# A change to a kernel

A Trainium2 kernel in raw Bass. Each change is traced through the code before it is run; then its result is given, and at the end why.

## The inputs

From the reference program:

~~~python
kernel_name = 'mk_seq_preln_d1_jaxref_r8_e61fa3'
~~~

The reference program's inputs, by name, type and shape:

~~~text
L0_attn_chunk: float32 [16, 512, 128]
L0_attn_Wq: float32 [128, 128]
L0_attn_bq: float32 [128]
L0_attn_Wk: float32 [128, 128]
L0_attn_bk: float32 [128]
L0_attn_Wv: float32 [128, 128]
L0_attn_bv: float32 [128]
L0_attn_Wo: float32 [128, 128]
L0_attn_bo: float32 [128]
L0_ffn_gate_w: float32 [8, 128]
L0_ffn_gate_b: float32 [8]
L0_ffn_w1: float32 [8, 256, 128]
L0_ffn_b1: float32 [8, 256]
L0_ffn_w3: float32 [8, 256, 128]
L0_ffn_b3: float32 [8, 256]
L0_ffn_w2: float32 [8, 128, 128]
L0_ffn_b2: float32 [8, 128]
L0_ffn_sw1: float32 [256, 128]
L0_ffn_sb1: float32 [256]
L0_ffn_sw3: float32 [256, 128]
L0_ffn_sb3: float32 [256]
L0_ffn_sw2: float32 [128, 128]
L0_ffn_sb2: float32 [128]
~~~

## The kernel

This version passes the check below.

~~~python
from contextlib import ExitStack
import concourse.bass as bass
from concourse import mybir
F32 = mybir.dt.float32
F32R = mybir.dt.float32r
ACT = mybir.ActivationFunctionType
ALU = mybir.AluOpType
AX_X = mybir.AxisListType.X
P = 128
D = 128
TOK = 512
CH = TOK // P
NR = 8
NE = NR + 1
LIMIT = 7.0
LN_EPS = 1e-5
DEN_EPS = 1e-6
ROUTE_STEPS = 7
LN_STEPS = 4
E_EXP = 6
C_BUP, C_BQ, C_BK, C_BV, C_SB2, N_COL = 0, 4 * NE, 4 * NE + 1, 4 * NE + 2, 4 * NE + 3, 4 * NE + 4
def block_kernel(nc, x_in, w_up, w_down, attn_w, cols, rows, gate_w, b2rows, out):
    NB = x_in.shape[0] // TOK
    x_b = x_in.rearrange("(b c p) d -> b p c d", c=CH, p=P)
    out_b = out.rearrange("(b c p) d -> b p c d", c=CH, p=P)
    cw_dram = nc.dram_tensor("cw_dram", [2, NR, TOK], F32, kind="Internal").ap()
    with ExitStack() as ctx:
        def sb(name, shape, dt=F32):
            return ctx.enter_context(nc.sbuf_tensor(name, shape, dt))
        def bank(name):
            return ctx.enter_context(nc.psum_tensor(name, [P, TOK], F32))
        def sem(name):
            return ctx.enter_context(nc.semaphore(name))
        up_f32 = sb("up_f32", [P, NE, 4, P])
        down_f32 = sb("down_f32", [P, NE, D])
        up_hi, up_lo = sb("up_hi", [P, NE, 4, P], F32R), sb("up_lo", [P, NE, 4, P], F32R)
        down_hi, down_lo = sb("down_hi", [P, NE, D], F32R), sb("down_lo", [P, NE, D], F32R)
        attn_sb = sb("attn_sb", [P, 4, P])
        wov = sb("wov", [P, D])
        bvo = sb("bvo", [P, D])
        bv_wide = sb("bv_wide", [P, P])
        col = sb("col", [P, N_COL])
        row = sb("row", [P, D + NR])
        gate_f32 = sb("gate_f32", [P, NR])
        gate_split = sb("gate_split", [P, 2, NR], F32R)
        b2_sb = sb("b2_sb", [NR, D])
        ident = sb("ident", [P, P])
        causal = sb("causal", [P, P])
        earlier = sb("earlier", [P, NR, NR])
        minus_half = sb("minus_half", [P, CH])
        x_sb = [sb(f"x_sb{i}", [P, CH, D]) for i in range(2)]
        stats1, mv1 = sb("stats1", [P, CH, 6]), sb("mv1", [P, 6, CH])
        stats2, mv2 = sb("stats2", [P, CH, 6]), sb("mv2", [P, 6, CH])
        var1, rstd1, shift1 = sb("var1", [P, CH]), sb("rstd1", [P, CH]), sb("shift1", [P, CH])
        var2, rstd2, shift2 = sb("var2", [P, CH]), sb("rstd2", [P, CH]), sb("shift2", [P, CH])
        xn = sb("xn", [P, CH, D])
        xnT = sb("xnT", [P, TOK])
        q_exp, q_relu, qf = sb("q_exp", [P, TOK]), sb("q_relu", [P, TOK]), sb("qf", [P, TOK])
        k_exp, k_relu, kf = sb("k_exp", [P, TOK]), sb("k_relu", [P, TOK]), sb("kf", [P, TOK])
        v1 = sb("v1", [P, CH, D + 1])
        a_diag = sb("a_diag", [P, CH, P])
        a_off = sb("a_off", [P, 6, P])
        x_bo = sb("x_bo", [P, CH, D])
        den, rden = sb("den", [P, CH]), sb("rden", [P, CH])
        y_sb = [sb(f"y_sb{i}", [P, CH, D]) for i in range(4)]
        yn = sb("yn", [P, CH, D])
        ynT_hi = [sb(f"ynT_hi{i}", [P, TOK], F32R) for i in range(2)]
        ynT_lo = [sb(f"ynT_lo{i}", [P, TOK], F32R) for i in range(2)]
        r_log = sb("r_log", [P, CH, NR])
        r_max, r_lg, r_ex = sb("r_max", [P, CH]), sb("r_lg", [P, CH, NR]), sb("r_ex", [P, CH, NR])
        r_sum, r_inv, r_sc = sb("r_sum", [P, CH]), sb("r_inv", [P, CH]), sb("r_sc", [P, CH, NR])
        r_b = sb("r_b", [P, CH, NR])
        r_gt, r_eq = sb("r_gt", [P, CH, NR, NR]), sb("r_eq", [P, CH, NR, NR])
        r_tie, r_before = sb("r_tie", [P, CH, NR, NR]), sb("r_before", [P, CH, NR, NR])
        r_place = sb("r_place", [P, CH, NR])
        r_cw = sb("r_cw", [P, CH, NR])
        cwT = [sb(f"cwT{i}", [NR, TOK]) for i in range(2)]
        cw_wide = sb("cw_wide", [P, NR, TOK])
        h3_sb = [[sb(f"h3_sb{i}{h}", [P, TOK]) for h in "gl"] for i in range(2)]
        gate_act = [sb(f"gate_act{i}", [P, TOK]) for i in range(2)]
        lin = [sb(f"lin{i}", [P, TOK]) for i in range(2)]
        glu = [sb(f"glu{i}", [P, TOK]) for i in range(2)]
        glu_w = [sb(f"glu_w{i}", [P, TOK]) for i in range(2)]
        act = [sb(f"act{i}", [P, TOK]) for i in range(2)]
        act_hi = [sb(f"act_hi{i}", [P, TOK], F32R) for i in range(2)]
        act_lo = [sb(f"act_lo{i}", [P, TOK], F32R) for i in range(2)]
        ffT = sb("ffT", [P, TOK])
        o_sb = [sb(f"o_sb{i}", [P, CH, D]) for i in range(2)]
        h_bank = [bank(f"h_bank{k}") for k in range(4)]
        ff_bank = bank("ff_bank")
        misc_bank = bank("misc_bank")
        at_bank = [bank(f"at_bank{k}") for k in range(2)]
        w_loaded = [sem(f"w_loaded{e}") for e in range(NE)]
        c_loaded, aw_loaded = sem("c_loaded"), sem("aw_loaded")
        x_loaded = [sem("x_loaded0"), sem("x_loaded1")]
        o_stored = [sem("o_stored0"), sem("o_stored1")]
        pool_const, dve_const = sem("pool_const"), sem("dve_const")
        w_hi_done, w_lo_done = sem("w_hi_done"), sem("w_lo_done")
        wov_mm, wov_ready = sem("wov_mm"), sem("wov_ready")
        ln1_step, ln2_step, route_step, den_step = (sem("ln1_step"), sem("ln2_step"),
                                                    sem("route_step"), sem("den_step"))
        rstd1_done, rstd2_done = sem("rstd1_done"), sem("rstd2_done")
        xn_ready, t1_done, xnT_ready = sem("xn_ready"), sem("t1_done"), sem("xnT_ready")
        q_mm, k_mm, v_mm = sem("q_mm"), sem("k_mm"), sem("v_mm")
        q_read, k_read = sem("q_read"), sem("k_read")
        qk_ready, v_ready = sem("qk_ready"), sem("v_ready")
        diag_mm, off_mm, off2_mm = sem("diag_mm"), sem("off_mm"), sem("off2_mm")
        diag_ready, off_ready, off2_ready = sem("diag_ready"), sem("off_ready"), sem("off2_ready")
        xbo_ready, num_mm, y_ready = sem("xbo_ready"), sem("num_mm"), sem("y_ready")
        yn_ready, t2_done = sem("yn_ready"), sem("t2_done")
        ynT_hi_ready, ynT_lo_ready = sem("ynT_hi_ready"), sem("ynT_lo_ready")
        gate_mm, lg_ready, ex_ready = sem("gate_mm"), sem("lg_ready"), sem("ex_ready")
        biased_ready, compared = sem("biased_ready"), sem("compared")
        order_step, before_ready = sem("order_step"), sem("before_ready")
        cw_ready, cwT_mm, cwT_ready = sem("cw_ready"), sem("cwT_mm"), sem("cwT_ready")
        h_ready, h3_copied, h_used = sem("h_ready"), sem("h3_copied"), sem("h_used")
        ga_ready, lin_ready, glu_ready = sem("ga_ready"), sem("lin_ready"), sem("glu_ready")
        cw_written, gluw_ready = sem("cw_written"), sem("gluw_ready")
        cw_loaded = [sem(f"cw_loaded{e}") for e in range(NR)]
        act_ready, act_hi_ready, act_lo_ready = sem("act_ready"), sem("act_hi_ready"), sem("act_lo_ready")
        down_done, ff_copied = sem("down_done"), sem("ff_copied")
        ffo_mm, o_ready = sem("ffo_mm"), sem("o_ready")
        OFF = [(0, 1), (0, 2), (0, 3), (2, 3), (1, 2), (1, 3)]
        def walk(eng, body):
            body(-2, 2, -1, False, False, False, True)
            body(-1, 3, -1, False, False, True, True)
            body(0, 0, 0, True, False, True, True)
            with eng.Fori(0, (NB - 4) // 4) as i:
                for j in range(1, 5):
                    body(4 * i + j, j % 4, 2 * i + j // 2, True, True, True, True)
            body(NB - 3, 1, (NB - 3) // 2, True, True, True, True)
            body(NB - 2, 2, (NB - 2) // 2, True, True, True, False)
            body(NB - 1, 3, (NB - 1) // 2, True, True, False, False)
            body(NB, 0, NB // 2, False, True, False, False)
        ROUTE_AT = {(6, 2): 0, (6, 3): 1, (6, 4): 4, (7, 4): 2, (8, 1): 3}
        block = ctx.enter_context(nc.Block())
        @block.sync
        def _(sp):
            sp.dma_start(x_sb[0][:], x_b[0]).then_inc(x_loaded[0], 16)
            sp.dma_start(col[:], cols).then_inc(c_loaded, 16)
            sp.dma_start(attn_sb[:], attn_w).then_inc(aw_loaded, 16)
            sp.dma_start(row[:], rows).then_inc(c_loaded, 16)
            sp.dma_start(gate_f32[:], gate_w).then_inc(c_loaded, 16)
            sp.dma_start(b2_sb[:], b2rows).then_inc(c_loaded, 16)
            sp.dma_start(x_sb[1][:], x_b[1]).then_inc(x_loaded[1], 16)
            for e in range(NE):
                sp.dma_start(up_f32[:, e], w_up[:, e]).then_inc(w_loaded[e], 16)
                sp.dma_start(down_f32[:, e], w_down[:, e]).then_inc(w_loaded[e], 16)
            def body(n, q, h, ff, old, late, early):
                par = q % 2
                if ff:
                    sp.wait_ge(cwT_ready, n + 1)
                    sp.dma_start(cw_dram[par], cwT[par][:]).then_inc(cw_written, 16)
                    sp.wait_ge(cw_written, 16 * n + 16)
                    for e in range(NR):
                        if not (isinstance(n, int) and n == 0):
                            sp.wait_ge(gluw_ready, NR * n - NR + e + 1)
                        sp.dma_start(cw_wide[:, e], cw_dram[par, e:e + 1].broadcast_to([P, TOK])).then_inc(cw_loaded[e], 16)
                if early and not (isinstance(n, int) and (n < -1 or n + 3 >= NB)):
                    sp.wait_ge(xbo_ready, n + 2)
                    sp.wait_ge(xn_ready, n + 2)
                    sp.dma_start(x_sb[1 - par][:], x_b[n + 3]).then_inc(x_loaded[1 - par], 16)
                if old:
                    sp.wait_ge(o_ready, n)
                    sp.dma_start(out_b[n - 1], o_sb[1 - par][:]).then_inc(o_stored[1 - par], 16)
            walk(sp, body)
            for i in range(2):
                sp.wait_ge(o_stored[i], 16 * (NB // 2))
        @block.scalar
        def _(act_e):
            def split_hi(e):
                act_e.wait_ge(w_loaded[e], 32)
                act_e.activation(up_hi[:, e], up_f32[:, e], ACT.Copy).then_inc(w_hi_done, 1)
                act_e.activation(down_hi[:, e], down_f32[:, e], ACT.Copy).then_inc(w_hi_done, 1)
            def normalize(dst, src, rstd, shift, ready):
                for c in range(CH):
                    i = act_e.activation(dst[:, c], src[:, c], ACT.Identity, bias=shift[:, c:c + 1],
                                         scale=rstd[:, c:c + 1])
                i.then_inc(ready, 1)
            act_e.wait_ge(wov_mm, 1)
            act_e.activation(wov[:], at_bank[1][:, 0:D], ACT.Copy).then_inc(wov_ready, 1)
            act_e.activation(bvo[:], at_bank[1][:, D:2 * D], ACT.Copy).then_inc(wov_ready, 1)
            def body(n, q, h, ff, old, late, early):
                par = q % 2
                m = n + 1
                for e in range(NE):
                    u, r = 9 * n + e, (par + e) % 2
                    if ff:
                        act_e.wait_ge(h_ready, 4 * u + 1)
                        act_e.activation(h3_sb[r][0][:], h_bank[0][:], ACT.Identity,
                                         bias=col[:, 4 * e:4 * e + 1]).then_inc(h3_copied, 1)
                    if early and e == 8:
                        act_e.wait_ge(off_mm, m + 2)
                        if late:
                            act_e.wait_ge(num_mm, 2 * m + 2)
                        act_e.activation(a_off[:, 0:4], at_bank[1][:].rearrange("p (k t) -> p k t", t=P),
                                         ACT.Copy).then_inc(off_ready, 1)
                    if late and e == 0:
                        act_e.wait_ge(off2_mm, m + 1)
                        act_e.activation(a_off[:, 4:6], at_bank[0][:, 0:2 * P].rearrange("p (k t) -> p k t", t=P),
                                         ACT.Copy).then_inc(off2_ready, 1)
                    if late and e == 4:
                        act_e.wait_ge(t2_done, m + 1)
                        act_e.activation(ynT_hi[1 - par][:], at_bank[1][:], ACT.Copy).then_inc(ynT_hi_ready, 1)
                    if late and e == 3:
                        act_e.wait_ge(rstd2_done, 2 * m + 2)
                        if not (isinstance(m, int) and m < 1):
                            act_e.wait_ge(t2_done, m)
                        normalize(yn, y_sb[(q + 1) % 4], rstd2, shift2, yn_ready)
                    if early and e == 3:
                        act_e.wait_ge(t1_done, m + 2)
                        if late:
                            act_e.wait_ge(v_mm, m + 1)
                        act_e.activation(xnT[:], at_bank[0][:], ACT.Copy).then_inc(xnT_ready, 1)
                    if ff:
                        act_e.wait_ge(h_ready, 4 * u + 3)
                        act_e.activation(h3_sb[r][1][:], h_bank[2][:], ACT.Identity,
                                         bias=col[:, 4 * e + 2:4 * e + 3]).then_inc(h3_copied, 1)
                    if late and e == 6:
                        act_e.wait_ge(lg_ready, m + 1)
                        act_e.activation(r_ex[:], r_lg[:], ACT.Exp).then_inc(ex_ready, 1)
                    if early and e == 6:
                        act_e.activation(q_exp[:], at_bank[1][:], ACT.Exp,
                                         bias=col[:, C_BQ:C_BQ + 1]).then_inc(q_read, 1)
                        act_e.activation(k_exp[:], at_bank[0][:], ACT.Exp,
                                         bias=col[:, C_BK:C_BK + 1]).then_inc(k_read, 1)
                    if ff and e == 0:
                        act_e.wait_ge(cwT_mm, n + 1)
                        act_e.activation(cwT[par][:], misc_bank[0:NR, :], ACT.Copy).then_inc(cwT_ready, 1)
                    if ff and e > 0 and e != E_EXP or old and e == 0:
                        act_e.wait_ge(act_ready, u)
                        if not (isinstance(u, int) and u < 3):
                            act_e.wait_ge(down_done, u - 2)
                        act_e.activation(act_hi[1 - r][:], act[1 - r][:], ACT.Copy).then_inc(act_hi_ready, 1)
                    if ff:
                        act_e.wait_ge(ga_ready, u + 1)
                        act_e.activation(glu[r][:], gate_act[r][:],
                                         ACT.Gelu_apprx_sigmoid).then_inc(glu_ready, 1)
                    if old and e == 1:
                        act_e.wait_ge(down_done, NE * n)
                        act_e.activation(ffT[:], ff_bank[:], ACT.Identity,
                                         bias=col[:, C_SB2:C_SB2 + 1]).then_inc(ff_copied, 1)
                    if early and e == 0:
                        act_e.wait_ge(rstd1_done, 2 * m + 4)
                        if late:
                            act_e.wait_ge(t1_done, m + 1)
                        normalize(xn, x_sb[par], rstd1, shift1, xn_ready)
                    if early and e == 5:
                        act_e.wait_ge(k_mm, m + 2)
                        if late:
                            act_e.wait_ge(qk_ready, 2 * m + 2)
                        act_e.activation(q_relu[:], at_bank[1][:], ACT.Relu,
                                         bias=col[:, C_BQ:C_BQ + 1]).then_inc(q_read, 1)
                        act_e.activation(k_relu[:], at_bank[0][:], ACT.Relu,
                                         bias=col[:, C_BK:C_BK + 1]).then_inc(k_read, 1)
                    if isinstance(n, int) and n == -1:
                        split_hi(e)
            walk(act_e, body)
        @block.vector
        def _(dve):
            def chunk_bc(small):
                return small.unsqueeze(2).to_broadcast([P, CH, NR])
            def norm_stats(src, stats, mv, var, step, m, used):
                for c in range(CH):
                    i = dve.bn_stats(stats[:, c], src[:, c])
                i.then_inc(step, 1)
                if not (isinstance(m, int) and m < 1):
                    dve.wait_ge(used, 2 * m)
                dve.wait_ge(step, LN_STEPS * m + 1)
                dve.tensor_tensor(mv[:, 0], stats[:, :, 1], stats[:, :, 4], ALU.add)
                dve.tensor_tensor(mv[:, 1], stats[:, :, 1], stats[:, :, 4], ALU.subtract)
                dve.tensor_tensor(mv[:, 2], stats[:, :, 2], stats[:, :, 5], ALU.add).then_inc(step, 1)
                dve.wait_ge(step, LN_STEPS * m + 2)
                dve.tensor_scalar(mv[:, 3], mv[:, 0], -0.5, None, ALU.mult)
                dve.tensor_scalar(mv[:, 5], mv[:, 2], 1.0 / D, LN_EPS, ALU.mult, ALU.add)
                dve.scalar_tensor_tensor(mv[:, 4], mv[:, 1], 0.25, mv[:, 1], ALU.mult, ALU.mult).then_inc(step, 1)
                dve.wait_ge(step, LN_STEPS * m + 3)
                dve.tensor_tensor(var[:], mv[:, 4], mv[:, 5], ALU.add).then_inc(step, 1)
            def routing_scores(m):
                dve.wait_ge(gate_mm, m + 1)
                lg = misc_bank[:, 0:2 * CH * NR].rearrange("p (c k r) -> p c k r", k=2, r=NR)
                dve.tensor_copy(r_lg[:], lg[:, :, 1]).then_inc(route_step, 1)
                dve.wait_ge(route_step, ROUTE_STEPS * m + 1)
                dve.tensor_tensor(r_log[:], lg[:, :, 0], r_lg[:], ALU.add).then_inc(route_step, 1)
                dve.wait_ge(route_step, ROUTE_STEPS * m + 2)
                dve.reduce_max(r_max[:], r_log[:], AX_X).then_inc(route_step, 1)
                dve.wait_ge(route_step, ROUTE_STEPS * m + 3)
                dve.tensor_tensor(r_lg[:], r_log[:], chunk_bc(r_max[:]), ALU.subtract).then_inc(lg_ready, 1)
            def routing_choice(m, piece):
                def after(i):
                    dve.wait_ge(route_step, ROUTE_STEPS * m + i)
                if piece == 0:
                    dve.wait_ge(ex_ready, m + 1)
                    dve.reduce_sum(r_sum[:], r_ex[:], AX_X).then_inc(route_step, 1)
                    after(4)
                    dve.reciprocal(r_inv[:], r_sum[:]).then_inc(route_step, 1)
                if piece == 1:
                    after(5)
                    dve.tensor_tensor(r_sc[:], r_ex[:], chunk_bc(r_inv[:]), ALU.mult).then_inc(route_step, 1)
                    after(6)
                    dve.tensor_tensor(r_b[:], r_sc[:], row[:, D:D + NR].unsqueeze(1).to_broadcast([P, CH, NR]),
                                      ALU.add).then_inc(biased_ready, 1)
                if piece == 4:
                    mine = r_b[:].unsqueeze(3).to_broadcast([P, CH, NR, NR])
                    other = r_b[:].unsqueeze(2).to_broadcast([P, CH, NR, NR])
                    dve.wait_ge(biased_ready, m + 1)
                    dve.tensor_tensor(r_gt[:], other, mine, ALU.is_gt)
                    dve.tensor_tensor(r_eq[:], other, mine, ALU.is_equal).then_inc(compared, 1)
                if piece == 2:
                    dve.wait_ge(before_ready, m + 1)
                    dve.reduce_sum(r_place[:], r_before[:], AX_X).then_inc(route_step, 1)
                if piece == 3:
                    after(7)
                    dve.scalar_tensor_tensor(r_cw[:], r_place[:], 2.0, r_sc[:], ALU.is_lt, ALU.mult).then_inc(cw_ready, 1)
            def body(n, q, h, ff, old, late, early):
                par = q % 2
                m = n + 1
                ahead = not (isinstance(n, int) and n + 3 >= NB)
                y = y_sb[(q + 1) % 4]
                for e in range(NE):
                    u, r = 9 * n + e, (par + e) % 2
                    def routing(place):
                        if late and (e, place) in ROUTE_AT:
                            routing_choice(m, ROUTE_AT[e, place])
                    if early and e == 8:
                        dve.wait_ge(diag_mm, m + 2)
                        if late:
                            dve.wait_ge(num_mm, 2 * m + 2)
                        dve.tensor_tensor(a_diag[:], at_bank[0][:].rearrange("p (c t) -> p c t", t=P),
                                          causal[:].unsqueeze(1).to_broadcast([P, CH, P]), ALU.mult).then_inc(diag_ready, 1)
                    if old and e == 3:
                        dve.wait_ge(ffo_mm, n)
                        if not (isinstance(n, int) and n < 3):
                            dve.wait_ge(o_stored[1 - par], 16 * (h - (1 if par == 0 else 0)))
                        dve.tensor_tensor(o_sb[1 - par][:], misc_bank[:].rearrange("p (c d) -> p c d", d=D),
                                          y_sb[(q + 3) % 4][:], ALU.add).then_inc(o_ready, 1)
                    if late and e == 1:
                        o = [at_bank[1 - g][:, 0:2 * (D + 1)].rearrange("p (c d) -> p c d", d=D + 1) for g in range(2)]
                        for g in range(2):
                            dve.wait_ge(num_mm, 2 * m + g + 1)
                            i = dve.tensor_scalar(den[:, 2 * g:2 * g + 2], o[g][:, :, D], DEN_EPS, None, ALU.add)
                        i.then_inc(den_step, 1)
                        dve.wait_ge(den_step, 2 * m + 1)
                        dve.reciprocal(rden[:], den[:]).then_inc(den_step, 1)
                        dve.wait_ge(den_step, 2 * m + 2)
                        dve.wait_ge(xbo_ready, m + 1)
                        for c in range(CH):
                            i = dve.scalar_tensor_tensor(y[:, c], o[c // 2][:, c % 2, 0:D], rden[:, c:c + 1], x_bo[:, c],
                                                         ALU.mult, ALU.add)
                        i.then_inc(y_ready, 1)
                    if late and e == 5:
                        routing_scores(m)
                    if ahead and e == 5:
                        dve.wait_ge(x_loaded[1 - par], 16 * (h + 2 + par))
                        norm_stats(x_sb[1 - par], stats1, mv1, var1, ln1_step, m + 2, rstd1_done)
                    if early and e == 6:
                        dve.wait_ge(v_mm, m + 2)
                        if late:
                            dve.wait_ge(num_mm, 2 * m + 2)
                        dve.tensor_tensor(v1[:, :, 0:D], misc_bank[:].rearrange("p (c d) -> p c d", d=D),
                                          bvo[:].unsqueeze(1).to_broadcast([P, CH, D]), ALU.add).then_inc(v_ready, 1)
                    if ff:
                        dve.wait_ge(h3_copied, 2 * u + 1)
                        dve.wait_ge(h_ready, 4 * u + 2)
                        dve.scalar_tensor_tensor(gate_act[r][:], h_bank[1][:], col[:, 4 * e + 1:4 * e + 2],
                                                 h3_sb[r][0][:], ALU.add, ALU.mult).then_inc(h_used, 1)
                    routing(0)
                    if late and e == 4:
                        dve.wait_ge(t2_done, m + 1)
                        dve.wait_ge(ynT_hi_ready, m + 1)
                        dve.tensor_tensor(ynT_lo[1 - par][:], at_bank[1][:], ynT_hi[1 - par][:].bitcast(F32),
                                          ALU.subtract).then_inc(ynT_lo_ready, 1)
                    if ff and e > 0 or old and e == 0:
                        dve.wait_ge(lin_ready, u)
                        if e == 1:
                            dve.wait_ge(glu_ready, u)
                            if not (isinstance(u, int) and u < 3):
                                dve.wait_ge(act_lo_ready, u - 2)
                            src = glu
                        else:
                            dve.wait_ge(gluw_ready, NR * n + (e - 1 if e else 0))
                            src = glu_w
                        dve.scalar_tensor_tensor(act[1 - r][:], lin[1 - r][:], 1.0, src[1 - r][:],
                                                 ALU.add, ALU.mult).then_inc(act_ready, 1)
                    if ff and e == E_EXP:
                        dve.wait_ge(act_ready, u)
                        dve.wait_ge(act_hi_ready, u - 1)
                        if not (isinstance(u, int) and u < 3):
                            dve.wait_ge(down_done, u - 2)
                        dve.tensor_copy(act_hi[1 - r][:], act[1 - r][:]).then_inc(act_hi_ready, 1)
                    routing(1)
                    if ff:
                        dve.wait_ge(h_used, 2 * u + 1)
                        dve.tensor_scalar(gate_act[r][:], gate_act[r][:], LIMIT, None, ALU.min).then_inc(ga_ready, 1)
                    routing(2)
                    if ff:
                        dve.wait_ge(h3_copied, 2 * u + 2)
                        dve.wait_ge(h_ready, 4 * u + 4)
                        dve.scalar_tensor_tensor(lin[r][:], h_bank[3][:], col[:, 4 * e + 3:4 * e + 4],
                                                 h3_sb[r][1][:], ALU.add, ALU.mult).then_inc(h_used, 1)
                    if early and e == 6:
                        dve.wait_ge(q_read, 2 * m + 4)
                        if late:
                            dve.wait_ge(off2_mm, m + 1)
                        dve.scalar_tensor_tensor(qf[:], q_exp[:], 1.0, q_relu[:], ALU.min, ALU.add).then_inc(qk_ready, 1)
                        dve.wait_ge(k_read, 2 * m + 4)
                        dve.scalar_tensor_tensor(kf[:], k_exp[:], 1.0, k_relu[:], ALU.min, ALU.add).then_inc(qk_ready, 1)
                    routing(3)
                    if late and e == 1:
                        dve.wait_ge(y_ready, m + 1)
                        norm_stats(y, stats2, mv2, var2, ln2_step, m, rstd2_done)
                    if ff:
                        dve.wait_ge(h_used, 2 * u + 2)
                        dve.tensor_scalar(lin[r][:], lin[r][:], LIMIT, -LIMIT, ALU.min, ALU.max).then_inc(lin_ready, 1)
                    routing(4)
            dve.wait_ge(x_loaded[0], 16)
            norm_stats(x_sb[0], stats1, mv1, var1, ln1_step, 0, rstd1_done)
            dve.wait_ge(c_loaded, 64)
            dve.tensor_copy(bv_wide[:], col[:, C_BV:C_BV + 1].to_broadcast([P, P])).then_inc(dve_const, 1)
            dve.tensor_copy(gate_split[:, 0], gate_f32[:]).then_inc(dve_const, 1)
            dve.wait_ge(dve_const, 2)
            dve.tensor_tensor(gate_split[:, 1], gate_f32[:], gate_split[:, 0].bitcast(F32), ALU.subtract).then_inc(dve_const, 1)
            dve.wait_ge(pool_const, 8)
            walk(dve, body)
        @block.gpsimd
        def _(pool):
            def ones_where_zero(t, base, pattern, chan, count):
                pool.wait_ge(pool_const, count)
                pool.affine_select(out=t, in_=t, compare_op=ALU.not_equal, fill=1.0, base=base,
                                   pattern=pattern, channel_multiplier=chan).then_inc(pool_const, 1)
            pool.memset(minus_half[:], -0.5).then_inc(pool_const, 1)
            pool.memset(ident[:], 0.0).then_inc(pool_const, 1)
            pool.memset(causal[:], 1.0).then_inc(pool_const, 1)
            pool.memset(v1[:], 1.0).then_inc(pool_const, 1)
            ones_where_zero(ident[:], 0, [[-1, P]], 1, 2)
            pool.memset(earlier[:], 1.0).then_inc(pool_const, 1)
            pool.wait_ge(pool_const, 3)
            pool.affine_select(out=causal[:], in_=causal[:], compare_op=ALU.is_ge, fill=0.0, base=0,
                               pattern=[[1, P]], channel_multiplier=-1).then_inc(pool_const, 1)
            pool.wait_ge(pool_const, 6)
            pool.affine_select(out=earlier[:], in_=earlier[:], compare_op=ALU.is_ge, fill=0.0, base=-1,
                               pattern=[[1, NR], [-1, NR]], channel_multiplier=0).then_inc(pool_const, 1)
            def rsqrt(var, mv, rstd, shift, step, m, done, used):
                pool.wait_ge(step, LN_STEPS * (m + 1))
                if not (isinstance(m, int) and m < 1):
                    pool.wait_ge(used, m)
                pool.tensor_tensor(rstd[:], var[:], minus_half[:], ALU.pow).then_inc(done, 1)
                pool.wait_ge(done, 2 * m + 1)
                pool.tensor_tensor(shift[:], mv[:, 3], rstd[:], ALU.mult).then_inc(done, 1)
            def body(n, q, h, ff, old, late, early):
                par = q % 2
                ahead = not (isinstance(n, int) and n + 3 >= NB)
                m = n + 1
                for e in range(NE):
                    u, r = 9 * n + e, (par + e) % 2
                    if late and e == 2:
                        rsqrt(var2, mv2, rstd2, shift2, ln2_step, m, rstd2_done, yn_ready)
                    if isinstance(n, int) and n == -2 and e == 0:
                        rsqrt(var1, mv1, rstd1, shift1, ln1_step, 0, rstd1_done, xn_ready)
                    if ahead and e == 6:
                        rsqrt(var1, mv1, rstd1, shift1, ln1_step, m + 2, rstd1_done, xn_ready)
                    lone = isinstance(n, int) and n == NB - 1
                    if lone and e >= 2:
                        pool.wait_ge(glu_ready, u + 1)
                        pool.wait_ge(cw_loaded[e - 1], 16 * n + 16)
                        pool.tensor_tensor(glu_w[r][:], glu[r][:], cw_wide[:, e - 1], ALU.mult).then_inc(gluw_ready, 1)
                    if ff and e > 0 or old and e == 0:
                        pool.wait_ge(act_hi_ready, u)
                        pool.tensor_tensor(act_lo[1 - r][:], act[1 - r][:], act_hi[1 - r][:].bitcast(F32),
                                           ALU.subtract).then_inc(act_lo_ready, 1)
                    if ff and e >= 1 and not (lone and e >= 2):
                        pool.wait_ge(glu_ready, u + 1)
                        pool.wait_ge(cw_loaded[e - 1], 16 * n + 16)
                        pool.tensor_tensor(glu_w[r][:], glu[r][:], cw_wide[:, e - 1], ALU.mult).then_inc(gluw_ready, 1)
                    if early and e == 8:
                        if isinstance(n, int) and n == -2:
                            pool.wait_ge(c_loaded, 64)
                        if late:
                            pool.wait_ge(y_ready, m + 1)
                        pool.tensor_tensor(x_bo[:], x_sb[par][:], row[:, 0:D].unsqueeze(1).to_broadcast([P, CH, D]),
                                           ALU.add).then_inc(xbo_ready, 1)
                    if late and e == 6:
                        pool.wait_ge(compared, m + 1)
                        for c in range(CH):
                            i = pool.tensor_tensor(r_tie[:, c], r_eq[:, c], earlier[:], ALU.mult)
                        i.then_inc(order_step, 1)
                        pool.wait_ge(order_step, m + 1)
                        pool.tensor_tensor(r_before[:], r_gt[:], r_tie[:], ALU.add).then_inc(before_ready, 1)
                    if isinstance(n, int) and n == -1:
                        pool.wait_ge(w_hi_done, 2 * e + 2)
                        pool.tensor_tensor(up_lo[:, e], up_f32[:, e], up_hi[:, e].bitcast(F32), ALU.subtract).then_inc(w_lo_done, 1)
                        pool.tensor_tensor(down_lo[:, e], down_f32[:, e], down_hi[:, e].bitcast(F32), ALU.subtract).then_inc(w_lo_done, 1)
            walk(pool, body)
        @block.tensor
        def _(pe):
            def three(out_ap, w_hi, w_lo, x_hi, x_lo, start=True, stop=True):
                pe.matmul(out_ap, w_hi, x_hi, start=start, stop=False)
                pe.matmul(out_ap, w_hi, x_lo, start=False, stop=False)
                return pe.matmul(out_ap, w_lo, x_hi, start=False, stop=stop)
            def transposes(dst, src):
                for c in range(CH):
                    i = pe.transpose(dst[:, c * P:(c + 1) * P], src(c), ident[:])
                return i
            pe.wait_ge(aw_loaded, 16)
            pe.wait_ge(dve_const, 1)
            pe.matmul(at_bank[1][:, 0:D], attn_sb[:, 2], attn_sb[:, 3], start=True, stop=True)
            pe.matmul(at_bank[1][:, D:2 * D], bv_wide[:], attn_sb[:, 3], start=True, stop=True).then_inc(wov_mm, 1)
            def scores(dst, s, t):
                return pe.matmul(dst, kf[:, s * P:(s + 1) * P], qf[:, t * P:(t + 1) * P], start=True, stop=True)
            pe.wait_ge(pool_const, 5)
            def up(n, par, e):
                u = 9 * n + e
                if e == 0:
                    pe.wait_ge(ynT_hi_ready, n + 1)
                    pe.wait_ge(ynT_lo_ready, n + 1)
                if isinstance(n, int) and n == 0:
                    pe.wait_ge(w_lo_done, 2 * e + 2)
                for k in range(4):
                    if not (isinstance(u, int) and u == 0):
                        pe.wait_ge(h_used if k % 2 else h3_copied, 2 * u - 1 + k // 2)
                    three(h_bank[k][:], up_hi[:, e, k], up_lo[:, e, k], ynT_hi[par][:],
                          ynT_lo[par][:]).then_inc(h_ready, 1)
            def down(n, par, e):
                pe.wait_ge(act_lo_ready, 9 * n + e + 1)
                if e == 0:
                    if not (isinstance(n, int) and n == 0):
                        pe.wait_ge(ff_copied, n)
                    pe.wait_ge(cwT_ready, n + 1)
                    pe.matmul(ff_bank[:], b2_sb[:], cwT[par][:], start=True, stop=False)
                r = (par + e) % 2
                three(ff_bank[:], down_hi[:, e], down_lo[:, e], act_hi[r][:], act_lo[r][:],
                      start=False, stop=(e == NE - 1)).then_inc(down_done, 1)
            def batch_rows(n):
                pe.wait_ge(ff_copied, n)
                transposes(misc_bank, lambda c: ffT[:, c * P:(c + 1) * P]).then_inc(ffo_mm, 1)
            def logits(n, par):
                pe.wait_ge(ynT_lo_ready, n + 2)
                if isinstance(n, int) and n == -1:
                    pe.wait_ge(dve_const, 3)
                elif not (isinstance(n, int) and n == 0):
                    pe.wait_ge(o_ready, n)
                for c in range(CH):
                    t = slice(c * P, (c + 1) * P)
                    dst = misc_bank[:, 2 * NR * c:2 * NR * (c + 1)]
                    pe.matmul(dst, ynT_hi[1 - par][:, t], gate_split[:].rearrange("p k r -> p (k r)"), start=True, stop=False)
                    i = pe.matmul(dst[:, 0:NR], ynT_lo[1 - par][:, t], gate_split[:, 0], start=False, stop=True)
                i.then_inc(gate_mm, 1)
            def body(n, q, h, ff, old, late, early):
                par = q % 2
                m = n + 1
                for e in range(NE):
                    if ff and not (isinstance(n, int) and n == 0 and e == 0):
                        up(n, par, e)
                    if ff and e == 0:
                        pe.wait_ge(cw_ready, n + 1)
                        if not (isinstance(n, int) and n + 1 >= NB):
                            pe.wait_ge(v_ready, n + 2)
                        for c in range(CH):
                            i = pe.transpose(misc_bank[0:NR, c * P:(c + 1) * P], r_cw[:, c], ident[:])
                        i.then_inc(cwT_mm, 1)
                    if ff and e >= 2:
                        down(n, par, e - 2)
                    if old and e < 2:
                        down(n - 1, 1 - par, NE - 2 + e)
                    if late and e == 0:
                        pe.wait_ge(v_ready, m + 1)
                        pe.wait_ge(off_ready, m + 1)
                        pe.wait_ge(off2_ready, m + 1)
                        for c in range(CH):
                            dst = at_bank[1 - c // 2][:, (c % 2) * (D + 1):(c % 2 + 1) * (D + 1)]
                            for s in range(c + 1):
                                w = a_diag[:, c] if s == c else a_off[:, OFF.index((s, c))]
                                i = pe.matmul(dst, w, v1[:, s], start=(s == 0), stop=(s == c))
                            if c % 2:
                                i.then_inc(num_mm, 1)
                    if old and e == 2:
                        batch_rows(n)
                    if early and e == 2:
                        if late:
                            pe.wait_ge(y_ready, m + 1)
                        pe.wait_ge(xn_ready, m + 2)
                        transposes(at_bank[0], lambda c: xn[:, c]).then_inc(t1_done, 1)
                    if late and e == 3:
                        pe.wait_ge(yn_ready, m + 1)
                        transposes(at_bank[1], lambda c: yn[:, c]).then_inc(t2_done, 1)
                    if late and e == 4:
                        logits(n, par)
                    if early and e == 4:
                        pe.wait_ge(xnT_ready, m + 2)
                        if late:
                            pe.wait_ge(ynT_lo_ready, m + 1)
                        if isinstance(n, int) and n == -2:
                            pe.wait_ge(wov_ready, 2)
                        pe.matmul(at_bank[1][:], attn_sb[:, 0], xnT[:], start=True, stop=True).then_inc(q_mm, 1)
                        pe.matmul(at_bank[0][:], attn_sb[:, 1], xnT[:], start=True, stop=True).then_inc(k_mm, 1)
                    if early and e == 5:
                        if late:
                            pe.wait_ge(lg_ready, m + 1)
                        for c in range(CH):
                            i = pe.matmul(misc_bank[:, c * D:(c + 1) * D], xnT[:, c * P:(c + 1) * P], wov[:],
                                          start=True, stop=True)
                        i.then_inc(v_mm, 1)
                    if isinstance(n, int) and n == -1 and e == 5:
                        up(0, 0, 0)
                    if early and e == 7:
                        pe.wait_ge(qk_ready, 2 * m + 4)
                        for c in range(CH):
                            i = scores(at_bank[0][:, c * P:(c + 1) * P], c, c)
                        i.then_inc(diag_mm, 1)
                        pe.wait_ge(k_read, 2 * m + 4)
                        for k in range(4):
                            i = scores(at_bank[1][:, k * P:(k + 1) * P], *OFF[k])
                        i.then_inc(off_mm, 1)
                    if early and e == 8:
                        pe.wait_ge(diag_ready, m + 2)
                        for k in range(2):
                            i = scores(at_bank[0][:, k * P:(k + 1) * P], *OFF[4 + k])
                        i.then_inc(off2_mm, 1)
            walk(pe, body)
def kernel(**inputs):
    import numpy as _np
    import concourse.bacc as _bacc
    from concourse import mybir as _mybir
    from concourse.bass_utils import run_bass_kernel_spmd as _run
    a = {k: _np.asarray(v) for k, v in inputs.items()}
    ffn, attn = "L0_ffn_", "L0_attn_"
    x = a[attn + "chunk"]
    def up(name):
        w = _np.concatenate([a[ffn + "s" + name][None], a[ffn + name]])
        return w.reshape(w.shape[0], -1, 2, w.shape[2]).transpose(3, 0, 2, 1)
    def up_bias(name):
        b = _np.concatenate([a[ffn + "s" + name][None], a[ffn + name]])
        return b.reshape(b.shape[0], -1, 2).transpose(1, 0, 2)
    w_up = _np.stack([up("w3"), up("w1")], axis=3).reshape(128, 9, 4, 128)
    b_up = _np.stack([up_bias("b3"), up_bias("b1")], axis=3).reshape(128, 36)
    w_down = _np.concatenate([a[ffn + "sw2"][None], a[ffn + "w2"]]).transpose(2, 0, 1)
    attn_w = _np.stack([a[attn + "Wq"].T, a[attn + "Wk"].T, a[attn + "Wv"], a[attn + "Wo"].T], axis=1)
    cols = _np.concatenate([b_up] + [a[k][:, None] for k in (attn + "bq", attn + "bk", attn + "bv", ffn + "sb2")], axis=1)
    rows = _np.broadcast_to(_np.concatenate([a[attn + "bo"], a[ffn + "gate_b"]])[None], (128, 136))
    arrays = {
        "in_x": x.reshape(-1, x.shape[-1]), "in_w_up": w_up, "in_w_down": w_down, "in_attn_w": attn_w,
        "in_cols": cols, "in_rows": rows, "in_gate_w": a[ffn + "gate_w"].T,
        "in_b2rows": a[ffn + "b2"],
    }
    arrays = {k: _np.ascontiguousarray(v) for k, v in arrays.items()}
    nc = _bacc.Bacc("TRN2", target_bir_lowering=False, num_devices=1)
    args = [nc.dram_tensor(k, v.shape, _mybir.dt.from_np(v.dtype), kind="ExternalInput").ap()
            for k, v in arrays.items()]
    args.append(nc.dram_tensor("out", arrays["in_x"].shape, _mybir.dt.float32, kind="ExternalOutput").ap())
    block_kernel(nc, *args)
    r = _run(nc, [arrays], core_ids=[0])
    return r.results[0]["out"].reshape(x.shape)
~~~

## The check

Each version is built for the chip and then run in the instruction-level simulator with its race detector on. The run must end, and the outputs must be finite and agree with the reference within bounds. A version can fail by a data race, a semaphore race, a deadlock, NaN or inf, wrong values, a read of memory that it has not written, or a refusal by the build. The simulator fills memory that was never written with NaN and refuses most reads of bytes that still belong to an earlier tile.

## Change 1, to the kernel above

~~~diff
--- before.py
+++ after.py
@@ -202,12 +202,17 @@
                     if late and e == 4:
                         act_e.wait_ge(t2_done, m + 1)
                         act_e.activation(ynT_hi[1 - par][:], at_bank[1][:], ACT.Copy).then_inc(ynT_hi_ready, 1)
+                    if early and e == 3 and not ff:
+                        act_e.wait_ge(t1_done, m + 2)
+                        if late:
+                            act_e.wait_ge(v_mm, m + 1)
+                        act_e.activation(xnT[:], at_bank[0][:], ACT.Copy).then_inc(xnT_ready, 1)
                     if late and e == 3:
                         act_e.wait_ge(rstd2_done, 2 * m + 2)
                         if not (isinstance(m, int) and m < 1):
                             act_e.wait_ge(t2_done, m)
                         normalize(yn, y_sb[(q + 1) % 4], rstd2, shift2, yn_ready)
-                    if early and e == 3:
+                    if early and e == 3 and ff:
                         act_e.wait_ge(t1_done, m + 2)
                         if late:
                             act_e.wait_ge(v_mm, m + 1)
@@ -583,16 +588,17 @@
                     if late and e == 3:
                         pe.wait_ge(yn_ready, m + 1)
                         transposes(at_bank[1], lambda c: yn[:, c]).then_inc(t2_done, 1)
+                    if early and e == 4:
+                        pe.wait_ge(xnT_ready, m + 2)
+                        if isinstance(n, int) and n == -2:
+                            pe.wait_ge(wov_ready, 2)
+                        pe.matmul(at_bank[0][:], attn_sb[:, 1], xnT[:], start=True, stop=True).then_inc(k_mm, 1)
                     if late and e == 4:
                         logits(n, par)
                     if early and e == 4:
-                        pe.wait_ge(xnT_ready, m + 2)
                         if late:
                             pe.wait_ge(ynT_lo_ready, m + 1)
-                        if isinstance(n, int) and n == -2:
-                            pe.wait_ge(wov_ready, 2)
                         pe.matmul(at_bank[1][:], attn_sb[:, 0], xnT[:], start=True, stop=True).then_inc(q_mm, 1)
-                        pe.matmul(at_bank[0][:], attn_sb[:, 1], xnT[:], start=True, stop=True).then_inc(k_mm, 1)
                     if early and e == 5:
                         if late:
                             pe.wait_ge(lg_ready, m + 1)
~~~

### Trace

1. The diff, hunk by hunk.
 - ScalarE, e == 3: the copy `xnT <- at_bank[0]` (waits `t1_done`, `v_mm`; increments `xnT_ready`) now stands before `normalize(yn...)` when `not ff`, and stays after it when `ff`.
 - TensorE, e == 4: the K matmul into `at_bank[0]` (wait `xnT_ready`; increments `k_mm`) moves before `logits`. The `wov_ready` wait moves with it. The Q matmul into `at_bank[1]` (`q_mm`) keeps `ynT_lo_ready` and becomes the later of the two.

2. Which trips does the ScalarE hunk alter? `not ff` with `early` holds for n=-2 and n=-1. At n=-2 `late` is false, so no normalize exists and order is unchanged. At n=-1 (m=0) `late` is true: the copy now precedes `normalize(yn)`. In `walk` ff is a Python bool, so each trip emits exactly one copy. The count of `xnT_ready` stays at one per early body.

3. Can the n=-1 reorder deadlock? The copy waits `t1_done >= 2` and `v_mm >= 1`. `t1_done` 2 comes from PE at e==2, after `y_ready >= 1` and `xn_ready >= 2`. `y_ready` is a DVE e==1 increment needing `num_mm` 2, `xbo_ready` 1 and den steps. `xn_ready` 2 is ScalarE at e==0, earlier. None needs `yn_ready`. PE issues the e==2 transposes before its `yn_ready` wait at e==3. The cycle does not form; normalize follows with `rstd2_done >= 2` from Pool.

4. Who reads `xnT` when n=-1 overwrites it? The earlier readers are the n=-2 Q and K matmuls and the V matmuls. `v_mm >= 1` covers V; PE completes matmuls in order (the Trainium skill's TensorE page), so V's completion covers Q and K in either order.

5. K earlier on PE: does `at_bank[0]` have its previous contents consumed? K overwrites the transposes that ScalarE copied. `xnT_ready >= m+2` comes after that copy, and the wait stands directly before K. Before the transposes, the o-output in `at_bank[0]` is read by DVE; `y_ready` guards that. Closed.

6. Does K need `ynT_lo_ready`? That wait protects `at_bank[1]`, where T2 results are read by ScalarE and DVE. K writes only `at_bank[0]`, and Q still waits directly before writing bank 1. `logits` itself also waits `ynT_lo_ready >= n+2`, equal to m+1. Bank 1 stays protected.

7. `k_mm` is the question: it was the later increment, so a wait on it covered Q as well. Its only waiter is ScalarE at e==5: `act_e.wait_ge(k_mm, m + 2)`, then `q_relu` reads `at_bank[1]` first, then `k_relu` reads `at_bank[0]`. No line waits on `q_mm`. With the new order `k_mm` may reach m+2 while `logits` and Q have not run.

8. Does another ScalarE wait cover Q? First trip n=-2: `late` is false, so no logits; K then Q run back to back. ScalarE at e==3 did the `xnT` copy, then at e==5 waits `k_mm >= 1` and reads `at_bank[1]` for `q_relu`. At n=-2, ff, old and late are false, so nothing else is awaited there. Q may be in flight or not started. Bank 1 holds `wov`/`bvo` products from the preamble, 256 columns; the rest was never written.

9. Steady trip, n=4 say: between, ScalarE at e==4 waits `h_ready`, up to 4u+3 for u=9n+4. Up matmuls for e==4 precede logits and Q on PE, so that does not cover Q. At e==5 it waits `h_ready >= 4u+1` and `4u+3` for e=5, and `ga_ready`, before the `q_relu`, which stands at the end of the e body. Up for e=5 is issued on PE after e==4's Q, and completes after it, so here Q is covered. At n=-1, ff is false; `up(0,0,0)` is not awaited until n=0. There ScalarE goes from the e==4 `ynT_hi` copy straight to `k_mm >= 2`, with `qk_ready` 2 from the previous trip: nothing covers Q, and logits plus the `ynT_lo` wait lie between K and Q.

10. Likewise the `wov_ready` wait moving to K is harmless: Q follows it. `q_exp` at e==6 reads bank 1 after `q_relu` on the same queue, with no further Q wait.

11. Weighing: in both n=-2 and n=-1, the bank 1 read by `q_relu` is unordered against Q's write of bank 1, a same-bank TensorE-write/ScalarE-read pair. At n=-2 the race detector meets it first; whether unwritten columns or NaN also show depends on timing, since Q completes about one matmul after K, but the missing order is there on every schedule. The forecast is a data race on `at_bank[1]`.

Verdict before the run: it fails with a data race (chance of passing: 4 in 100).

### Result

The version read memory that it had not written, or went out of bounds.

~~~text
RuntimeError: Attempt to read data for psum tensor at_bank1 (id: 8) accessed memory that's partially uninitialized
~~~

## Trying a fix

Steps 7 and 8 found this fault. The message's at_bank1 is the bank `q_relu` reads at n=-2, and "partially uninitialized" fits its 256 unwritten columns. ScalarE's wait must count the later product, Q, whose `q_mm` also covers K.

~~~diff
--- before.py
+++ after.py
@@ -252,5 +252,5 @@
                         normalize(xn, x_sb[par], rstd1, shift1, xn_ready)
                     if early and e == 5:
-                        act_e.wait_ge(k_mm, m + 2)
+                        act_e.wait_ge(q_mm, m + 2)
                         if late:
                             act_e.wait_ge(qk_ready, 2 * m + 2)
~~~

`q_mm` rises once per early trip, so m + 2 is the same count as before. Q is issued after K and completes after it, so both banks are written before `q_relu` and `k_relu`. `k_mm` loses its only waiter, which harms nothing. Q needs no later ScalarE work than the e == 4 copy of `ynT_hi`, so a cycle is unlikely. A second fault hidden by the first is the remaining risk, and looks small. Chance of passing: 95 in 100.

The patched version passed the check.

The run confirms that waiting for Q's count closes the fault; the patched version was not run on a chip. The patch cures it by supplying the missing order, and K still stands before `logits`. It gives up only the chance to start the K reads at e == 5 while Q is pending. An order that would keep that chance, which was not run, is `k_relu` first behind `k_mm`, then `q_relu` behind `q_mm`. No run tested either hunk of change 1 alone.

## Why change 1 failed

A semaphore wait covers only work that completes before the counted increment. The rule rests on the Trainium skill's TensorE page, where matmuls complete in program order. Before the change Q was issued first, so `k_mm` covered both banks. A chip would be harmed (not run): ScalarE could read old bank contents, and by the skill's PSUM page a TensorE write and a ScalarE read colliding in one bank and quadrant give wrong data.

The trace in hindsight. Steps 7 and 8 reached the cause, and step 8 even noted "the rest was never written". The forecast failed in step 11, which ranked the race first and said that whether unwritten columns show "depends on timing". It left the first trip's timing unworked: Q directly follows K on PE at n = -2, and ScalarE is freed by K's own increment, so an early read of the whole bank meets columns that nothing has yet written. The check lists such a read as its own failure, and that was the outcome to forecast.

Step 9's account of steady trips is right: for e=5 the `4u+1` wait already covers Q, because the first e=5 up group is issued after Q. Its word "straight" for n = -1 is wrong, since `split_hi(4)` runs on ScalarE between the `ynT_hi` copy and the `k_mm` wait, but its `w_loaded[4]` wait does not cover Q. The n = -1 finding stands: there `k_mm >= 2` leaves Q uncovered, and the patched version's wait covers that trip too.

To carry over. When two matmuls swap order and a consumer waits only on the semaphore of the formerly later one, check that consumer's reads of the other's bank, and on the first trip work out whether the read runs before the write and compare the columns read with those already written to choose between a race and an uninitialized read.
